# A change to a kernel

A Trainium2 kernel in raw Bass. Each change is traced through the code before it is run; then its result is given, and at the end why.

## The inputs

From the reference program:

~~~python
kernel_name = 'mk_gnn_preln_d1_gnn_r8_4a04e2'
_drawn_inputs = setup_inputs
def setup_inputs(seed: int=0):
    np.random.seed(seed)
    _w = jnp.asarray
    def _rec_inputs():
        import jax
        import jax.numpy as jnp
        _gk = jax.random.key(seed)
        x = -0.0003713 + 1 * jax.random.normal(jax.random.fold_in(_gk, 1), (12500, 128), jnp.float32)
        src = jax.random.randint(jax.random.fold_in(_gk, 2), (200000,), 0, 12500, jnp.int32)
        dst = jnp.minimum((12500 * jax.random.uniform(jax.random.fold_in(_gk, 3), (200000,)) ** 2.0).astype(jnp.int32), 99999)
        _o = jnp.argsort(dst, stable=True)
        src = src[_o]
        dst = dst[_o]
        edge_type_4 = jax.random.randint(jax.random.fold_in(_gk, 12), (200000,), 0, 4, jnp.int32)
        return (x, src, dst, edge_type_4)
    x, src, dst, edge_type_4 = _rec_inputs()
    def _L0_gnn_setup():
        import jax, jax.numpy as jnp
        import numpy as np
        N_NODES = 12500
        N_EDGES = 75000
        IN_FEATS = 128
        OUT_FEATS = 128
        N_ETYPES = 4
        key = jax.random.key(seed)
        k_x, k_ei, k_et, k_w, k_b = jax.random.split(key, 5)
        x = jax.random.normal(k_x, (N_NODES, IN_FEATS), dtype=jnp.float32)
        edge_index = jax.random.randint(k_ei, (2, N_EDGES), 0, N_NODES, dtype=jnp.int64)
        edge_types = jax.random.randint(k_et, (N_EDGES,), 0, N_ETYPES, dtype=jnp.int64)
        W = jax.random.normal(k_w, (N_ETYPES, IN_FEATS, OUT_FEATS), dtype=jnp.float32) * (1.0 / np.sqrt(IN_FEATS))
        b = jax.random.normal(k_b, (N_ETYPES, OUT_FEATS), dtype=jnp.float32) * 0.01
        return {'x': x, 'edge_index': edge_index, 'edge_types': edge_types, 'W': W, 'b': b}
    _L0_gnn_all = _L0_gnn_setup()
    _L0_gnn_in = {k: v for k, v in _L0_gnn_all.items() if k in ('W', 'b')}
    del _L0_gnn_all
    return {'x': x, 'src': src, 'dst': dst, 'edge_type_4': edge_type_4, 'L0_gnn_W': _L0_gnn_in['W'], 'L0_gnn_b': _L0_gnn_in['b']}
def setup_inputs(seed=0):
    import zlib
    import numpy as np
    out = dict(_drawn_inputs(seed))
    spreads = {}
    factors = {'L0_gnn_b': 2.754}
    for name, (base, spread) in spreads.items():
        noise = np.random.default_rng([zlib.crc32(name.encode()), seed]).standard_normal(out[name].shape)
        drawn = base * np.exp(spread * noise) if base else spread * noise
        out[name] = jnp.asarray(drawn.astype(out[name].dtype))
    for name, factor in factors.items():
        out[name] = (out[name] * factor).astype(out[name].dtype)
    return out
~~~

## The kernel

This version passes the check below. Parts that the changes do not touch are left out, as marked.

~~~python
import concourse.bass as bass
import numpy as np
from concourse import mybir
F32 = mybir.dt.float32
I32 = mybir.dt.int32
ALU = mybir.AluOpType
ACT = mybir.ActivationFunctionType
AX = mybir.AxisListType
P = 128
EPS = 1e-5
SB_TILES = 8
SLOTS = 5
BANKS = 4
LAG = 3
EARLY_SBS = 15
EARLY_ROUNDS = 2
GROUP = 14
STATS_STEPS = 7
STORE_TILES = (14, 28, 42, 56, 70, 84, 94)
Y_SLOTS = 7
def gnn_program(nc, x, src, dst, etype, w, b, out, table):
    n_nodes, d = x.shape
    n_edges = src.shape[0]
    n_types = w.shape[0]
    ydim = n_types * d
    node_tiles = -(-n_nodes // P)
    full_node_tiles = n_nodes // P
    node_tail = n_nodes - full_node_tiles * P
# ... lines 29 to 31 left out
    groups = node_tiles // GROUP
    full_chunks = full_edge_tiles // P
    tail_rows = full_edge_tiles - full_chunks * P
    chunks = 2 * groups
    sb_per_chunk = P // SB_TILES
    full_sbs = edge_tiles // SB_TILES
    last_tiles = edge_tiles - full_sbs * SB_TILES
    rounds = (full_sbs - EARLY_SBS) // SLOTS
    early_tiles = EARLY_SBS * SB_TILES
    pad_dst = node_tiles * P - 1
    type_step = 1 << pad_dst.bit_length()
    assert d == P and n_types * P == 512 and node_tiles % GROUP == 0 and GROUP % Y_SLOTS == 0 and GROUP % 2 == 0
    assert BANKS == LAG + 1 and SLOTS > LAG
    assert rounds * SLOTS + EARLY_SBS == full_sbs and last_tiles and edge_tail and node_tail
    assert full_node_tiles % GROUP == GROUP - 1 and full_chunks < chunks and early_tiles <= P and pad_dst >= n_nodes and n_types * type_step < 1 << 24
    def sb(name, shape, dt=F32):
        return nc.alloc_sbuf_tensor(name, shape, dt)
    def ps(name, shape):
        return nc.alloc_psum_tensor(name, shape, F32)
    def sem(name):
        return nc.alloc_semaphore(name)
    acc = sb("acc", [P, node_tiles, d])
    table_row = sb("table_row", [P, chunks, P], I32)
    dst_col = sb("dst_col", [P, chunks, P])
    ident = sb("ident", [P, P])
    node_iota = sb("node_iota", [P, P])
    tile_base = sb("tile_base", [P, node_tiles])
    key_iota = sb("key_iota", [P, n_types, P])
    w_sb = sb("w_sb", [d, n_types, d])
    eps = sb("eps", [P, 1])
    lists = sb("lists", [P, 3 * chunks, P], I32)
# ... lines 63 to 67 left out
    lohi_sb = sb("lohi_sb", [chunks, 2, sb_per_chunk], I32)
    ranges_by_chunk = sb("ranges_by_chunk", [chunks, sb_per_chunk, 4], I32)
    ranges = sb("ranges", [1, chunks, sb_per_chunk * 4], I32)
    order = sb("order", [1, full_sbs + 1])
    store_after = sb("store_after", [1, len(STORE_TILES)], I32)
    bias = sb("bias", [P, ydim])
    stats = sb("stats", [P, GROUP, 6])
# ... lines 75 to 86 left out
    early_x = sb("early_x", [P, early_tiles, d])
# ... lines 88 to 96 left out
    early_onehot = stage[:, key_end:key_end + SB_TILES * P].rearrange("p (t n) -> p t n", n=P)
# ... lines 98 to 100 left out
    h_sums = bias[:, :].rearrange("f (t n) -> f t n", n=P)
    edge_counts = sb("edge_counts", [P, P])
    b_rows = sb("b_rows", [P, d])
    own_messages = sb("messages", [P, SLOTS - 1, SB_TILES, d])
    own_onehot = sb("onehot", [P, SB_TILES, P])
    assert d == P and SLOTS * SB_TILES <= 3 * chunks
    shared = [lists[:, k * SB_TILES:(k + 1) * SB_TILES, :].bitcast(F32) for k in range(SLOTS)]
    messages = [own_messages[:, k, :, :] for k in range(SLOTS - 1)] + [shared[SLOTS - 1]]
    onehots = [own_onehot[:, :, :]] + shared[0:SLOTS - 1]
    ps_y = ps("ps_y", [P, 2, 512])
    ps_sum = ps("ps_sum", [P, BANKS, 512])
    ps_t = ps_sum[:, BANKS - 2:BANKS, :]
    ps_i = ps("ps_i", [P, 4, P])
    ps_node = ps("ps_node", [P, P])
    ps_key = ps_i[:, :, :].rearrange("p t n -> p (t n)")
    loaded_src0 = sem("loaded_src0")
    loaded_first = sem("loaded_first")
    loaded_edges = sem("loaded_edges")
# ... lines 119 to 123 left out
    consts = sem("consts")
    own_steps = sem("own_steps")
# ... lines 126 to 135 left out
    lohi_transposed = sem("lohi_transposed")
    ranges_made = sem("ranges_made")
    ranges_ready = sem("ranges_ready")
    stats_taken = sem("stats_taken")
    mean_var_ready = sem("mean_var_ready")
    std_ready = sem("std_ready")
    rstd_ready = sem("rstd_ready")
    norm_ready = sem("norm_ready")
    h_ready = sem("h_ready")
# ... lines 145 to 159 left out
    e_used = sem("e_used")
# ... lines 161 to 163 left out
    onehot_ready = [sem(f"onehot_ready{half}") for half in range(2)]
    first_half_done = sem("first_half_done")
    pair_done = sem("pair_done")
    pair_added = sem("pair_added")
    store_after_ready = sem("store_after_ready")
    sbs_passed = sem("sbs_passed")
    stored = sem("stored")
    flat_ranges = ranges[:, :, :].rearrange("p c s -> p (c s)")
    flat_rows = table_row[:, :, :].rearrange("p c t -> p (c t)")
    flat_dst = dst_col[:, :, :].rearrange("p c t -> p (c t)")
    flat_acc = acc[:, :, :].rearrange("p n f -> p (n f)")
# ... lines 175 to 180 left out
    max_pairs = full_sbs * node_tiles + node_tiles
    def halves(tiles):
        return (0, -(-tiles // 2)), (-(-tiles // 2), tiles)
    def wait(eng, signal, value):
        if not isinstance(value, int) or value > 0:
            eng.wait_ge(signal, value)
    def load_range(eng, s):
        regs = [eng.alloc_register(f"{eng.engine.name}_{n}_{nc.next_id()}") for n in ("lo", "hi")]
        eng.reg_load(regs, flat_ranges[0:1, bass.ds(s * 4, 2)])
        return (eng.snap(regs[0], min_val=0, max_val=node_tiles - 1),
                eng.snap(regs[1], min_val=1, max_val=node_tiles), regs)
    def counter(eng, name, start=0):
        reg = eng.alloc_register(f"{eng.engine.name}_{name}")
        eng.reg_mov(reg, start)
        return reg, lambda: eng.snap(reg, min_val=start, max_val=max_pairs + start)
    def groups_of(eng, group):
        group(0, False)
        with eng.Fori(1, groups - 1) as g:
            group(g, False)
        group(groups - 1, True)
    with nc.Block() as block:
        @block.sync
        def _(sp):
# ... lines 204 to 220 left out
            def sp_group(g, tiles):
                if tiles:
                    wait(sp, loaded_x_rest, g * 16)
                    at = (g + 2) * GROUP
                    sp.dma_start(flat_acc[:, bass.ds(at * d, tiles * d)].rearrange("p (n f) -> p n f", f=d),
                                 x[bass.ds(at * P, tiles * P), :].rearrange("(n p) f -> p n f", p=P)).then_inc(loaded_x_rest, 16)
                for i in range(GROUP):
                    n = g * GROUP + i
                    sp.wait_ge(y_ready, n + 3)
                    sp.dma_start(table[bass.ds(n * P, P), :], y[:, i % Y_SLOTS, :]).then_inc(y_stored[i % Y_SLOTS], 16)
# ... lines 231 to 234 left out
            with sp.Fori(groups - 2, groups) as g:
                sp_group(g, 0)
            sp.wait_ge(ranges_made, 1)
            sp.dma_start(ranges[:, :, :], ranges_by_chunk[:, :, :].rearrange("c s k -> c (s k)")).then_inc(ranges_ready, 16)
            sp.wait_ge(store_after_ready, 1)
            at = 0
            for n, end in enumerate(STORE_TILES):
                last_touched = sp.value_load(store_after[0:1, n:n + 1], min_val=0, max_val=full_sbs + 1)
                sp.wait_ge(sbs_passed, last_touched + LAG)
                sp.dma_start(out[at * P:end * P, :].rearrange("(n p) f -> p n f", p=P), acc[:, at:end, :]).then_inc(stored, 16)
                at = end
            sp.wait_ge(sbs_passed, full_sbs + 1 + LAG)
            sp.dma_start(out[at * P:full_node_tiles * P, :].rearrange("(n p) f -> p n f", p=P),
                         acc[:, at:full_node_tiles, :]).then_inc(stored, 16)
            sp.dma_start(out[full_node_tiles * P:n_nodes, :], acc[0:node_tail, full_node_tiles, :]).then_inc(stored, 16)
            sp.wait_ge(stored, (len(STORE_TILES) + 2) * 16)
        @block.gpsimd
        def _(pool):
# ... lines 253 to 258 left out
            pool.iota(tile_base[:, :], pattern=[[P, node_tiles]], base=0, channel_multiplier=0,
                      allow_small_or_imprecise_dtypes=True).then_inc(consts, 1)
            pool.iota(key_iota[:, :, :], pattern=[[type_step, n_types], [1, P]], base=0, channel_multiplier=0,
                      allow_small_or_imprecise_dtypes=True).then_inc(consts, 1)
            run = EARLY_ROUNDS * SLOTS
            mixed = EARLY_SBS * (run + 1)
            for part, pattern, base in ((order[:, 0:EARLY_SBS], [[run + 1, EARLY_SBS]], run + 1),
                                        (order[:, EARLY_SBS:mixed].rearrange("p (i m) -> p i m", m=run),
                                         [[run + 1, EARLY_SBS], [1, run]], 1),
                                        (order[:, mixed:full_sbs + 1], [[1, full_sbs + 1 - mixed]], mixed + 1)):
                pool.iota(part, pattern=pattern, base=base, channel_multiplier=0,
                          allow_small_or_imprecise_dtypes=True).then_inc(consts, 1)
            pool.wait_ge(early_cols, 1)
            for t in range(early_tiles):
                pool.indirect_dma_start(early_x[:, t, :], None, x,
                                        bass.IndirectOffsetOnAxis(ap=src_col[:, t:t + 1], axis=0)).then_inc(early_gathered, 16)
            for k in range(Y_SLOTS):
                pool.wait_ge(y_stored[k], 16 * node_tiles // Y_SLOTS)
# ... lines 277 to 290 left out
        def _(act):
# ... lines 292 to 335 left out
            with act.Fori(0, EARLY_SBS) as i:
# ... lines 337 to 340 left out
                for t in range(SB_TILES):
                    nc.scalar.activation(e_h[:, t, :], flat_early[:, bass.ds((i * SB_TILES + t) * d, d)], ACT.Relu,
                                         bias=e_shift[:, t:t + 1], scale=e_rstd[:, t:t + 1]).then_inc(e_h_ready, 1)
                lo, hi, regs = load_range(act, i)
                with act.Fori(lo, hi):
                    p = pair()
                    act.wait_ge(key_onehot_free, p * (SB_TILES // 2) + (SB_TILES // 2 + 2))
                    nc.scalar.copy(h_sums[:, :, :], ps_y[:, 0, :].rearrange("f (t n) -> f t n", n=P))
                    nc.scalar.copy(edge_counts[:, :], ps_y[:, 1, 0:P]).then_inc(h_sums_ready, 1)
# ... lines 350 to 353 left out
        def _(dve):
# ... lines 355 to 424 left out
                    if i in index_steps:
                        index_to_f32(g, index_steps.index(i))
            groups_of(dve, dve_group)
            dve.wait_ge(lohi_transposed, 2)
            for m, op in enumerate((ALU.min, ALU.max)):
                nc.vector.tensor_reduce(lohi_sb[:, m, :], ps_t[0:chunks, m, 0:P].rearrange("c (s t) -> c s t", t=SB_TILES),
                                        AX.X, op).then_inc(own_steps, 1)
            nc.vector.memset(ranges_by_chunk[:, :, :], 0).then_inc(own_steps, 1)
            dve.wait_ge(own_steps, 3)
            nc.vector.tensor_scalar(lohi_sb[:, :, :], lohi_sb[:, :, :], P.bit_length() - 1, None,
                                    ALU.arith_shift_right).then_inc(own_steps, 1)
            dve.wait_ge(own_steps, 4)
            nc.vector.tensor_copy(ranges_by_chunk[:, :, 0], lohi_sb[:, 0, :]).then_inc(own_steps, 1)
            dve.wait_ge(own_steps, 5)
            nc.vector.tensor_scalar_add(ranges_by_chunk[:, :, 1], lohi_sb[:, 1, :], 1.0).then_inc(ranges_made, 1)
            nc.vector.memset(type_mask[:, :, :], 0.0).then_inc(own_steps, 1)
            nc.vector.memset(ps_sum[:, :, 0:d], 0.0).then_inc(pair_added, 1)
            dve.wait_ge(early_transposed, 2)
            nc.vector.tensor_copy(type_col[:, :], ps_i[:, 0, 0:early_tiles]).then_inc(own_steps, 1)
            dve.wait_ge(own_steps, 7)
            dve.wait_ge(index_cols, groups + 1)
            dve.wait_ge(consts, 8)
            nc.vector.scalar_tensor_tensor(out=key_col[:, :], in0=type_col[:, :], scalar=float(type_step),
                                           in1=dst_col[:, 0, 0:early_tiles], op0=ALU.mult, op1=ALU.add).then_inc(own_steps, 1)
            nc.vector.tensor_copy(ps_node[:, :], node_iota[:, :]).then_inc(iotas_in_psum, 1)
            nc.vector.tensor_copy(ps_key, key_iota[:, :, :].rearrange("p t n -> p (t n)")).then_inc(iotas_in_psum, 1)
            dve.wait_ge(own_steps, 8)
            dve.wait_ge(ranges_ready, 16)
            for k in range(Y_SLOTS):
                dve.wait_ge(y_stored[k], 16 * node_tiles // Y_SLOTS)
            los = flat_ranges.rearrange("p (s k) -> p s k", k=4)[:, 0:full_sbs + 1, 0]
            for n, end in enumerate(STORE_TILES):
                nc.vector.scalar_tensor_tensor(out=last_touch[:, n, :], in0=los, scalar=float(end), in1=order[:, :],
                                               op0=ALU.is_lt, op1=ALU.mult).then_inc(own_steps, 1)
            dve.wait_ge(own_steps, 8 + len(STORE_TILES))
            nc.vector.tensor_reduce(store_after[:, :], last_touch[:, :, :], AX.X, ALU.max).then_inc(store_after_ready, 1)
            dve.wait_ge(early_gathered, 16 * early_tiles)
            dve.sem_inc(key_onehot_free, 2)
            dve.wait_ge(iotas_in_psum, 2)
            pair_reg, pair = counter(dve, "pair", 1)
            p_reg, early_count = counter(dve, "early_pair")
            needed_reg = dve.alloc_register("dve_pairs_needed")
            tile_regs = [counter(dve, f"tile_{n}_before")[0] for n in range(1, LAG + 1)]
            def add_sums(q, tile_reg, ahead=0):
                tile = dve.snap(tile_reg, min_val=0, max_val=node_tiles - 1)
                dve.wait_ge(pair_added, q + ahead)
                dve.wait_ge(pair_done, q + ahead)
                at = flat_acc[:, bass.ds(tile * d, d)]
                return nc.vector.tensor_tensor(at, at, ps_sum[:, bass.ds((q + (1 + ahead)) % BANKS, 1), 0:d], ALU.add)
            def superblock(s, home, tiles, early=False):
                lo, hi, regs = load_range(dve, s)
                dve.reg_mov(needed_reg, 1)
                with dve.Fori(lo, hi) as j:
                    q = pair()
                    needed = dve.snap(needed_reg, min_val=1, max_val=max_pairs + LAG)
                    for half, (a, z) in enumerate(halves(tiles)):
                        dve.wait_ge(pair_done if half else first_half_done, needed)
                        nc.vector.scalar_tensor_tensor(
                            out=home[:, a:z, :],
                            in0=ps_node[:, :].unsqueeze(1).broadcast_to([P, z - a, P]),
                            scalar=tile_base[:, bass.ds(j, 1)],
                            in1=flat_dst[:, bass.ds(s * SB_TILES + a, z - a)].unsqueeze(2).broadcast_to([P, z - a, P]),
                            op0=ALU.add, op1=ALU.is_equal).then_inc(onehot_ready[half], 1)
                    if early:
                        p = early_count()
                        for u in range(tiles // 2):
                            dve.wait_ge(key_onehot_free, p * (tiles // 2) + (u + 1))
                            nc.vector.scalar_tensor_tensor(
                                out=key_onehot[:, u % 2, :, :],
                                in0=ps_key.unsqueeze(1).broadcast_to([P, 2, ydim]),
                                scalar=tile_base[:, bass.ds(j, 1)],
                                in1=key_col[:, bass.ds(s * SB_TILES + 2 * u, 2)].unsqueeze(2).broadcast_to([P, 2, ydim]),
                                op0=ALU.add, op1=ALU.is_equal).then_inc(key_onehot_ready, 1)
                        dve.reg_add(p_reg, p_reg, 1)
                    add_sums(q, tile_regs[LAG - 1]).then_inc(pair_added, 1)
                    for n in range(LAG - 1, 0, -1):
                        dve.reg_mov(tile_regs[n], tile_regs[n - 1])
                    dve.reg_mov(tile_regs[0], j)
                    dve.reg_add(needed_reg, pair_reg, LAG)
                    dve.reg_add(pair_reg, pair_reg, 1)
                dve.wait_ge(pair_added, pair())
                dve.sem_inc(sbs_passed, 1)
                for r in regs:
                    dve.free_register(r)
            def early_rows(i):
                for t in range(SB_TILES):
                    nc.vector.bn_stats(e_stats[:, t, :], flat_early[:, bass.ds((i * SB_TILES + t) * d, d)]).then_inc(e_stats_taken, 1)
                dve.wait_ge(e_stats_taken, (i + 1) * SB_TILES)
                dve.wait_ge(e_used, i + 1)
                nc.vector.tensor_tensor(
                    type_mask[:, :, 0:n_types], node_iota[:, 0:n_types].unsqueeze(1).broadcast_to([P, SB_TILES, n_types]),
                    type_col[:, bass.ds(i * SB_TILES, SB_TILES)].unsqueeze(2).broadcast_to([P, SB_TILES, n_types]),
                    ALU.is_equal).then_inc(e_mask_ready, 1)
                for t in range(SB_TILES):
                    nc.vector.bn_aggr(e_mean_var[:, t, :], e_stats[:, t, :]).then_inc(e_mean_var_ready, 1)
            def early_norm(i):
                dve.wait_ge(e_std_ready, i + 1)
                nc.vector.reciprocal(e_rstd[:, :], e_std[:, :]).then_inc(e_rstd_ready, 1)
                dve.wait_ge(e_rstd_ready, i + 1)
                nc.vector.scalar_tensor_tensor(out=e_shift[:, :], in0=e_mean_var[:, :, 0], scalar=-1.0,
                                               in1=e_rstd[:, :], op0=ALU.mult, op1=ALU.mult).then_inc(e_norm_ready, 1)
            with dve.Fori(0, EARLY_SBS) as i:
                s = EARLY_SBS + i * (EARLY_ROUNDS * SLOTS)
                for m in range(EARLY_ROUNDS * SLOTS):
                    superblock(s + m, onehots[m % SLOTS], SB_TILES)
                    if m == LAG:
                        early_rows(i)
                    elif m == 2 * LAG:
                        early_norm(i)
                superblock(i, early_onehot, SB_TILES, early=True)
            with dve.Fori(EARLY_SBS * EARLY_ROUNDS, rounds) as i:
                for k in range(SLOTS):
                    superblock(EARLY_SBS + i * SLOTS + k, onehots[k], SB_TILES)
            superblock(full_sbs, onehots[0], last_tiles)
            last = pair()
            for n in range(LAG):
                add_sums(last, tile_regs[LAG - 1 - n], n).then_inc(pair_added, 1)
            dve.wait_ge(pair_added, last + LAG)
            dve.sem_inc(sbs_passed, LAG)
        @block.tensor
        def _(pe):
# ... lines 546 to 589 left out
            def pairs_done_since(signal):
                pe.wait_ge(pair_done, pe.snap(first_reg, min_val=1, max_val=max_pairs + 1) + (LAG - 1))
                pe.sem_inc(signal, 1)
            def superblock(s, k, tiles, needed, frees):
                lo, hi, regs = load_range(pe, s)
                pe.reg_mov(first_reg, pair_reg)
                with pe.Fori(lo, hi):
                    q = pair()
                    pe.wait_ge(gathered[k], needed)
                    pe.wait_ge(pair_added, q)
                    for half, (a, z) in enumerate(halves(tiles)):
                        pe.wait_ge(onehot_ready[half], q)
                        for t in range(a, z):
                            ins = nc.tensor.matmul(ps_sum[:, bass.ds(q % BANKS, 1), 0:d], onehots[k][:, t, :],
                                                   messages[k][:, t, :], start=(t == 0), stop=(t == tiles - 1))
                        ins.then_inc(pair_done if half else first_half_done, 1)
                    pe.reg_add(pair_reg, pair_reg, 1)
                if frees is not None:
                    pairs_done_since(slot_free[frees])
                for r in regs:
                    pe.free_register(r)
            def early_superblock(i):
                lo, hi, regs = load_range(pe, i)
                pe.reg_mov(first_reg, pair_reg)
                with pe.Fori(lo, hi):
                    q, p = pair(), early_count()
                    pe.wait_ge(e_mask_ready, i + 1)
                    for half, (a, z) in enumerate(halves(SB_TILES)):
                        pe.wait_ge(onehot_ready[half], q)
                        for t in range(a, z):
                            ins = nc.tensor.matmul(ps_y[:, 1, 0:P], type_mask[:, t, :], early_onehot[:, t, :],
                                                   start=(t == 0), stop=(t == SB_TILES - 1))
                        if half == 0:
                            ins.then_inc(first_half_done, 1)
                    pe.wait_ge(e_h_ready, (i + 1) * SB_TILES)
                    for u in range(SB_TILES // 2):
                        pe.wait_ge(key_onehot_ready, p * (SB_TILES // 2) + (u + 1))
                        for t in range(2):
                            ins = nc.tensor.matmul(ps_y[:, 0, :], e_h[:, 2 * u + t, :], key_onehot[:, u % 2, t, :],
                                                   start=(u == 0 and t == 0), stop=(u == SB_TILES // 2 - 1 and t == 1))
                        ins.then_inc(key_onehot_free, 1)
                    pe.wait_ge(pair_added, q)
                    pe.wait_ge(h_sums_ready, p + 1)
                    for t in range(n_types):
                        nc.tensor.matmul(ps_sum[:, bass.ds(q % BANKS, 1), 0:d], h_sums[:, t, :], w_sb[:, t, :],
                                         start=(t == 0), stop=False)
                    nc.tensor.matmul(ps_sum[:, bass.ds(q % BANKS, 1), 0:d], edge_counts[:, :], b_rows[:, :],
                                     start=False, stop=True).then_inc(pair_done, 1)
                    pe.reg_add(pair_reg, pair_reg, 1)
                    pe.reg_add(p_reg, p_reg, 1)
                pairs_done_since(slot_free[SLOTS - 1])
                pe.sem_inc(e_used, 1)
                for r in regs:
                    pe.free_register(r)
            def table_round(i, first_frees):
                for k in range(SLOTS):
                    superblock(EARLY_SBS + i * SLOTS + k, k, SB_TILES, (i + 1) * (16 * SB_TILES), k - 1 if k else first_frees)
            with pe.Fori(0, EARLY_SBS) as i:
                for m in range(EARLY_ROUNDS):
                    table_round(i * EARLY_ROUNDS + m, SLOTS - 1 if m else None)
                early_superblock(i)
            table_round(EARLY_SBS * EARLY_ROUNDS, None)
            with pe.Fori(EARLY_SBS * EARLY_ROUNDS + 1, rounds) as i:
                table_round(i, SLOTS - 1)
            superblock(full_sbs, 0, last_tiles, rounds * 16 * SB_TILES + 16 * last_tiles, None)
_INS = ["x", "src", "dst", "edge_type_4", "L0_gnn_W", "L0_gnn_b"]
def kernel(**inputs):
    import concourse.bacc as _bacc
    from concourse.bass_utils import run_bass_kernel_spmd as _run
    nc = _bacc.Bacc("TRN2", target_bir_lowering=False, num_devices=1)
    arrays, args = {}, []
    for name in _INS:
        a = np.ascontiguousarray(inputs[name])
        arrays[f"in_{name}"] = a
        args.append(nc.dram_tensor(f"in_{name}", a.shape, mybir.dt.from_np(a.dtype), kind="ExternalInput").ap())
    n_nodes, d = inputs["x"].shape
    n_types = inputs["L0_gnn_W"].shape[0]
    args.append(nc.dram_tensor("out", (n_nodes, d), F32, kind="ExternalOutput").ap())
    rows = -(-n_nodes // P) * P
    args.append(nc.dram_tensor("message_table", (rows, n_types * d), F32).ap())
    gnn_program(nc, *args)
    r = _run(nc, [arrays], core_ids=[0])
    return r.results[0]["out"]
~~~

## The check

Each version is built for the chip and then run in the instruction-level simulator with its race detector on. The run must end, and the outputs must be finite and agree with the reference within bounds. A version can fail by a data race, a semaphore race, a deadlock, NaN or inf, wrong values, a read of memory that it has not written, or a refusal by the build. The simulator fills memory that was never written with NaN and refuses most reads of bytes that still belong to an earlier tile.

## Change 1, to the kernel above

~~~diff
--- before.py
+++ after.py
@@ -18,6 +18,8 @@
 STATS_STEPS = 7
 STORE_TILES = (14, 28, 42, 56, 70, 84, 94)
 Y_SLOTS = 7
+OWN_ROUNDS = 2
+TURN = 4
 def gnn_program(nc, x, src, dst, etype, w, b, out, table):
     n_nodes, d = x.shape
     n_edges = src.shape[0]
@@ -38,6 +40,8 @@
     last_tiles = edge_tiles - full_sbs * SB_TILES
     rounds = (full_sbs - EARLY_SBS) // SLOTS
     early_tiles = EARLY_SBS * SB_TILES
+    window_rounds = rounds - OWN_ROUNDS
+    own_sbs = OWN_ROUNDS * SLOTS + 1
     pad_dst = node_tiles * P - 1
     type_step = 1 << pad_dst.bit_length()
     assert d == P and n_types * P == 512 and node_tiles % GROUP == 0 and GROUP % Y_SLOTS == 0 and GROUP % 2 == 0
@@ -50,7 +54,8 @@
         return nc.alloc_psum_tensor(name, shape, F32)
     def sem(name):
         return nc.alloc_semaphore(name)
-    acc = sb("acc", [P, node_tiles, d])
+    assert EARLY_SBS * EARLY_ROUNDS < window_rounds and node_tiles <= early_tiles and d == P
+    acc = sb("acc", [P, node_tiles + 1, d])
     table_row = sb("table_row", [P, chunks, P], I32)
     dst_col = sb("dst_col", [P, chunks, P])
     ident = sb("ident", [P, P])
@@ -68,6 +73,14 @@
     lohi_sb = sb("lohi_sb", [chunks, 2, sb_per_chunk], I32)
     ranges_by_chunk = sb("ranges_by_chunk", [chunks, sb_per_chunk, 4], I32)
     ranges = sb("ranges", [1, chunks, sb_per_chunk * 4], I32)
+    flat_lists = lists[:, :, :].rearrange("p c n -> p (c n)")
+    sbs = chunks * sb_per_chunk
+    shared_words = SLOTS * SB_TILES * P
+    all_ranges = flat_lists[:, 0:sbs * 4]
+    window_lo = flat_lists[:, shared_words:shared_words + sbs].bitcast(F32)
+    window_base = flat_lists[:, shared_words + sbs:shared_words + sbs + SLOTS + 1].bitcast(F32)
+    assert sbs * 4 <= shared_words and shared_words + sbs + SLOTS + 1 <= 3 * chunks * P
+    ranges_row = nc.dram_tensor("ranges_row", (1, sbs * 4), I32).ap()
     order = sb("order", [1, full_sbs + 1])
     store_after = sb("store_after", [1, len(STORE_TILES)], I32)
     bias = sb("bias", [P, ydim])
@@ -103,7 +116,6 @@
     b_rows = sb("b_rows", [P, d])
     own_messages = sb("messages", [P, SLOTS - 1, SB_TILES, d])
     own_onehot = sb("onehot", [P, SB_TILES, P])
-    assert d == P and SLOTS * SB_TILES <= 3 * chunks
     shared = [lists[:, k * SB_TILES:(k + 1) * SB_TILES, :].bitcast(F32) for k in range(SLOTS)]
     messages = [own_messages[:, k, :, :] for k in range(SLOTS - 1)] + [shared[SLOTS - 1]]
     onehots = [own_onehot[:, :, :]] + shared[0:SLOTS - 1]
@@ -112,6 +124,7 @@
     ps_t = ps_sum[:, BANKS - 2:BANKS, :]
     ps_i = ps("ps_i", [P, 4, P])
     ps_node = ps("ps_node", [P, P])
+    x_rows = early_x[:, 0:node_tiles, :]
     ps_key = ps_i[:, :, :].rearrange("p t n -> p (t n)")
     loaded_src0 = sem("loaded_src0")
     loaded_first = sem("loaded_first")
@@ -136,6 +149,16 @@
     lohi_transposed = sem("lohi_transposed")
     ranges_made = sem("ranges_made")
     ranges_ready = sem("ranges_ready")
+    ranges_written = sem("ranges_written")
+    ranges_everywhere = sem("ranges_everywhere")
+    windows_ready = sem("windows_ready")
+    base_made = sem("base_made")
+    acc_cleared = sem("acc_cleared")
+    last_window_added = sem("last_window_added")
+    windows_summed = sem("windows_summed")
+    x_reloaded = sem("x_reloaded")
+    tiles_turned = sem("tiles_turned")
+    tiles_made = sem("tiles_made")
     stats_taken = sem("stats_taken")
     mean_var_ready = sem("mean_var_ready")
     std_ready = sem("std_ready")
@@ -189,6 +212,10 @@
         eng.reg_load(regs, flat_ranges[0:1, bass.ds(s * 4, 2)])
         return (eng.snap(regs[0], min_val=0, max_val=node_tiles - 1),
                 eng.snap(regs[1], min_val=1, max_val=node_tiles), regs)
+    def load_windows(eng, s):
+        regs = [eng.alloc_register(f"{eng.engine.name}_{n}_{nc.next_id()}") for n in ("first", "windows")]
+        eng.reg_load(regs, flat_ranges[0:1, bass.ds(s * 4 + 2, 2)])
+        return regs[0], eng.snap(regs[1], min_val=1, max_val=node_tiles), regs
     def counter(eng, name, start=0):
         reg = eng.alloc_register(f"{eng.engine.name}_{name}")
         eng.reg_mov(reg, start)
@@ -236,14 +263,24 @@
                 sp_group(g, 0)
             sp.wait_ge(ranges_made, 1)
             sp.dma_start(ranges[:, :, :], ranges_by_chunk[:, :, :].rearrange("c s k -> c (s k)")).then_inc(ranges_ready, 16)
+            sp.dma_start(ranges_row.rearrange("a (c m) -> (a c) m", c=chunks), ranges_by_chunk[:, :, :].rearrange("c s k -> c (s k)")
+                         ).then_inc(ranges_written, 16)
+            sp.wait_ge(ranges_written, 16)
+            sp.dma_start(all_ranges, ranges_row.broadcast_to([P, sbs * 4])).then_inc(ranges_everywhere, 16)
+            sp.wait_ge(e_used, EARLY_SBS + 1)
+            for at in range(0, node_tiles, GROUP):
+                tiles = min(GROUP, full_node_tiles - at)
+                sp.dma_start(x_rows[:, at:at + tiles, :], x[at * P:(at + tiles) * P, :].rearrange("(n p) f -> p n f", p=P)
+                             ).then_inc(x_reloaded, 16)
+            sp.dma_start(x_rows[0:node_tail, full_node_tiles, :], x[full_node_tiles * P:n_nodes, :]).then_inc(x_reloaded, 16)
             sp.wait_ge(store_after_ready, 1)
             at = 0
             for n, end in enumerate(STORE_TILES):
-                last_touched = sp.value_load(store_after[0:1, n:n + 1], min_val=0, max_val=full_sbs + 1)
-                sp.wait_ge(sbs_passed, last_touched + LAG)
+                last_touched = sp.value_load(store_after[0:1, n:n + 1], min_val=0, max_val=own_sbs)
+                sp.wait_ge(sbs_passed, last_touched + (1 + LAG))
                 sp.dma_start(out[at * P:end * P, :].rearrange("(n p) f -> p n f", p=P), acc[:, at:end, :]).then_inc(stored, 16)
                 at = end
-            sp.wait_ge(sbs_passed, full_sbs + 1 + LAG)
+            sp.wait_ge(sbs_passed, own_sbs + 1 + LAG)
             sp.dma_start(out[at * P:full_node_tiles * P, :].rearrange("(n p) f -> p n f", p=P),
                          acc[:, at:full_node_tiles, :]).then_inc(stored, 16)
             sp.dma_start(out[full_node_tiles * P:n_nodes, :], acc[0:node_tail, full_node_tiles, :]).then_inc(stored, 16)
@@ -260,14 +297,10 @@
                       allow_small_or_imprecise_dtypes=True).then_inc(consts, 1)
             pool.iota(key_iota[:, :, :], pattern=[[type_step, n_types], [1, P]], base=0, channel_multiplier=0,
                       allow_small_or_imprecise_dtypes=True).then_inc(consts, 1)
-            run = EARLY_ROUNDS * SLOTS
-            mixed = EARLY_SBS * (run + 1)
-            for part, pattern, base in ((order[:, 0:EARLY_SBS], [[run + 1, EARLY_SBS]], run + 1),
-                                        (order[:, EARLY_SBS:mixed].rearrange("p (i m) -> p i m", m=run),
-                                         [[run + 1, EARLY_SBS], [1, run]], 1),
-                                        (order[:, mixed:full_sbs + 1], [[1, full_sbs + 1 - mixed]], mixed + 1)):
-                pool.iota(part, pattern=pattern, base=base, channel_multiplier=0,
-                          allow_small_or_imprecise_dtypes=True).then_inc(consts, 1)
+            first_own = full_sbs + 1 - own_sbs
+            pool.memset(order[:, 0:first_own], 0.0).then_inc(consts, 1)
+            pool.iota(order[:, first_own:full_sbs + 1], pattern=[[1, own_sbs]], base=1, channel_multiplier=0,
+                      allow_small_or_imprecise_dtypes=True).then_inc(consts, 1)
             pool.wait_ge(early_cols, 1)
             for t in range(early_tiles):
                 pool.indirect_dma_start(early_x[:, t, :], None, x,
@@ -341,8 +374,8 @@
                 for t in range(SB_TILES):
                     nc.scalar.activation(e_h[:, t, :], flat_early[:, bass.ds((i * SB_TILES + t) * d, d)], ACT.Relu,
                                          bias=e_shift[:, t:t + 1], scale=e_rstd[:, t:t + 1]).then_inc(e_h_ready, 1)
-                lo, hi, regs = load_range(act, i)
-                with act.Fori(lo, hi):
+                first, windows, regs = load_windows(act, i)
+                with act.Fori(0, windows):
                     p = pair()
                     act.wait_ge(key_onehot_free, p * (SB_TILES // 2) + (SB_TILES // 2 + 2))
                     nc.scalar.copy(h_sums[:, :, :], ps_y[:, 0, :].rearrange("f (t n) -> f t n", n=P))
@@ -425,30 +458,38 @@
                     if i in index_steps:
                         index_to_f32(g, index_steps.index(i))
             groups_of(dve, dve_group)
+            dve.wait_ge(h_ready, node_tiles)
+            nc.vector.memset(acc[:, :, :], 0.0).then_inc(acc_cleared, 1)
             dve.wait_ge(lohi_transposed, 2)
             for m, op in enumerate((ALU.min, ALU.max)):
                 nc.vector.tensor_reduce(lohi_sb[:, m, :], ps_t[0:chunks, m, 0:P].rearrange("c (s t) -> c s t", t=SB_TILES),
                                         AX.X, op).then_inc(own_steps, 1)
             nc.vector.memset(ranges_by_chunk[:, :, :], 0).then_inc(own_steps, 1)
             dve.wait_ge(own_steps, 3)
+            nc.vector.tensor_copy(ranges_by_chunk[:, :, 2], lohi_sb[:, 0, :]).then_inc(own_steps, 1)
+            nc.vector.tensor_tensor(ranges_by_chunk[:, :, 3], lohi_sb[:, 1, :], lohi_sb[:, 0, :], ALU.subtract).then_inc(own_steps, 1)
+            dve.wait_ge(own_steps, 5)
             nc.vector.tensor_scalar(lohi_sb[:, :, :], lohi_sb[:, :, :], P.bit_length() - 1, None,
                                     ALU.arith_shift_right).then_inc(own_steps, 1)
-            dve.wait_ge(own_steps, 4)
+            nc.vector.tensor_scalar(ranges_by_chunk[:, :, 3], ranges_by_chunk[:, :, 3], P.bit_length() - 1, None,
+                                    ALU.arith_shift_right).then_inc(own_steps, 1)
+            dve.wait_ge(own_steps, 7)
             nc.vector.tensor_copy(ranges_by_chunk[:, :, 0], lohi_sb[:, 0, :]).then_inc(own_steps, 1)
-            dve.wait_ge(own_steps, 5)
-            nc.vector.tensor_scalar_add(ranges_by_chunk[:, :, 1], lohi_sb[:, 1, :], 1.0).then_inc(ranges_made, 1)
+            nc.vector.tensor_scalar_add(ranges_by_chunk[:, :, 1], lohi_sb[:, 1, :], 1.0).then_inc(own_steps, 1)
+            dve.wait_ge(own_steps, 9)
+            nc.vector.tensor_scalar_add(ranges_by_chunk[:, :, 3], ranges_by_chunk[:, :, 3], 1.0).then_inc(ranges_made, 1)
             nc.vector.memset(type_mask[:, :, :], 0.0).then_inc(own_steps, 1)
             nc.vector.memset(ps_sum[:, :, 0:d], 0.0).then_inc(pair_added, 1)
             dve.wait_ge(early_transposed, 2)
             nc.vector.tensor_copy(type_col[:, :], ps_i[:, 0, 0:early_tiles]).then_inc(own_steps, 1)
-            dve.wait_ge(own_steps, 7)
+            dve.wait_ge(own_steps, 11)
             dve.wait_ge(index_cols, groups + 1)
-            dve.wait_ge(consts, 8)
+            dve.wait_ge(consts, 7)
             nc.vector.scalar_tensor_tensor(out=key_col[:, :], in0=type_col[:, :], scalar=float(type_step),
                                            in1=dst_col[:, 0, 0:early_tiles], op0=ALU.mult, op1=ALU.add).then_inc(own_steps, 1)
             nc.vector.tensor_copy(ps_node[:, :], node_iota[:, :]).then_inc(iotas_in_psum, 1)
             nc.vector.tensor_copy(ps_key, key_iota[:, :, :].rearrange("p t n -> p (t n)")).then_inc(iotas_in_psum, 1)
-            dve.wait_ge(own_steps, 8)
+            dve.wait_ge(own_steps, 12)
             dve.wait_ge(ranges_ready, 16)
             for k in range(Y_SLOTS):
                 dve.wait_ge(y_stored[k], 16 * node_tiles // Y_SLOTS)
@@ -456,35 +497,53 @@
             for n, end in enumerate(STORE_TILES):
                 nc.vector.scalar_tensor_tensor(out=last_touch[:, n, :], in0=los, scalar=float(end), in1=order[:, :],
                                                op0=ALU.is_lt, op1=ALU.mult).then_inc(own_steps, 1)
-            dve.wait_ge(own_steps, 8 + len(STORE_TILES))
+            dve.wait_ge(own_steps, 12 + len(STORE_TILES))
             nc.vector.tensor_reduce(store_after[:, :], last_touch[:, :, :], AX.X, ALU.max).then_inc(store_after_ready, 1)
+            dve.wait_ge(ranges_everywhere, 16)
+            nc.vector.tensor_copy(window_lo, all_ranges.rearrange("p (s k) -> p s k", k=4)[:, :, 2]).then_inc(windows_ready, 1)
             dve.wait_ge(early_gathered, 16 * early_tiles)
             dve.sem_inc(key_onehot_free, 2)
+            dve.wait_ge(windows_ready, 1)
+            dve.wait_ge(acc_cleared, 1)
             dve.wait_ge(iotas_in_psum, 2)
             pair_reg, pair = counter(dve, "pair", 1)
             p_reg, early_count = counter(dve, "early_pair")
             needed_reg = dve.alloc_register("dve_pairs_needed")
-            tile_regs = [counter(dve, f"tile_{n}_before")[0] for n in range(1, LAG + 1)]
-            def add_sums(q, tile_reg, ahead=0):
-                tile = dve.snap(tile_reg, min_val=0, max_val=node_tiles - 1)
+            column_reg, _ = counter(dve, "column")
+            column_regs = [counter(dve, f"column_{n}_before")[0] for n in range(1, LAG + 1)]
+            def add_sums(q, before, ahead=0):
+                column = dve.snap(before, min_val=0, max_val=node_tiles * P - 1)
                 dve.wait_ge(pair_added, q + ahead)
                 dve.wait_ge(pair_done, q + ahead)
-                at = flat_acc[:, bass.ds(tile * d, d)]
+                at = flat_acc[:, bass.ds(column, P)]
                 return nc.vector.tensor_tensor(at, at, ps_sum[:, bass.ds((q + (1 + ahead)) % BANKS, 1), 0:d], ALU.add)
-            def superblock(s, home, tiles, early=False):
-                lo, hi, regs = load_range(dve, s)
+            def make_onehot(s, home, tiles, base):
+                needed = dve.snap(needed_reg, min_val=1, max_val=max_pairs + LAG)
+                for half, (a, z) in enumerate(halves(tiles)):
+                    dve.wait_ge(pair_done if half else first_half_done, needed)
+                    nc.vector.scalar_tensor_tensor(
+                        out=home[:, a:z, :],
+                        in0=ps_node[:, :].unsqueeze(1).broadcast_to([P, z - a, P]),
+                        scalar=base,
+                        in1=flat_dst[:, bass.ds(s * SB_TILES + a, z - a)].unsqueeze(2).broadcast_to([P, z - a, P]),
+                        op0=ALU.add, op1=ALU.is_equal).then_inc(onehot_ready[half], 1)
+            def next_pair(q):
+                add_sums(q, column_regs[LAG - 1]).then_inc(pair_added, 1)
+                for n in range(LAG - 1, 0, -1):
+                    dve.reg_mov(column_regs[n], column_regs[n - 1])
+                dve.reg_mov(column_regs[0], column_reg)
+                dve.reg_add(needed_reg, pair_reg, LAG)
+                dve.reg_add(pair_reg, pair_reg, 1)
+            def superblock(s, home, base_at, tiles, early=False):
+                first, windows, regs = load_windows(dve, s)
+                dve.reg_mov(column_reg, first)
                 dve.reg_mov(needed_reg, 1)
-                with dve.Fori(lo, hi) as j:
+                with dve.Fori(0, windows) as j:
                     q = pair()
-                    needed = dve.snap(needed_reg, min_val=1, max_val=max_pairs + LAG)
-                    for half, (a, z) in enumerate(halves(tiles)):
-                        dve.wait_ge(pair_done if half else first_half_done, needed)
-                        nc.vector.scalar_tensor_tensor(
-                            out=home[:, a:z, :],
-                            in0=ps_node[:, :].unsqueeze(1).broadcast_to([P, z - a, P]),
-                            scalar=tile_base[:, bass.ds(j, 1)],
-                            in1=flat_dst[:, bass.ds(s * SB_TILES + a, z - a)].unsqueeze(2).broadcast_to([P, z - a, P]),
-                            op0=ALU.add, op1=ALU.is_equal).then_inc(onehot_ready[half], 1)
+                    base = window_base[:, base_at:base_at + 1]
+                    nc.vector.tensor_tensor(base, window_lo[:, bass.ds(s, 1)], tile_base[:, bass.ds(j, 1)], ALU.add).then_inc(base_made, 1)
+                    dve.wait_ge(base_made, q)
+                    make_onehot(s, home, tiles, base)
                     if early:
                         p = early_count()
                         for u in range(tiles // 2):
@@ -492,20 +551,46 @@
                             nc.vector.scalar_tensor_tensor(
                                 out=key_onehot[:, u % 2, :, :],
                                 in0=ps_key.unsqueeze(1).broadcast_to([P, 2, ydim]),
-                                scalar=tile_base[:, bass.ds(j, 1)],
+                                scalar=base,
                                 in1=key_col[:, bass.ds(s * SB_TILES + 2 * u, 2)].unsqueeze(2).broadcast_to([P, 2, ydim]),
                                 op0=ALU.add, op1=ALU.is_equal).then_inc(key_onehot_ready, 1)
                         dve.reg_add(p_reg, p_reg, 1)
-                    add_sums(q, tile_regs[LAG - 1]).then_inc(pair_added, 1)
-                    for n in range(LAG - 1, 0, -1):
-                        dve.reg_mov(tile_regs[n], tile_regs[n - 1])
-                    dve.reg_mov(tile_regs[0], j)
-                    dve.reg_add(needed_reg, pair_reg, LAG)
-                    dve.reg_add(pair_reg, pair_reg, 1)
+                    next_pair(q)
+                    dve.reg_add(column_reg, column_reg, P)
+                for r in regs:
+                    dve.free_register(r)
+            def own_superblock(s, home, tiles):
+                lo, hi, regs = load_range(dve, s)
+                dve.reg_mov(needed_reg, 1)
+                with dve.Fori(lo, hi) as j:
+                    q = pair()
+                    make_onehot(s, home, tiles, tile_base[:, bass.ds(j, 1)])
+                    dve.reg_mul(column_reg, j, P)
+                    next_pair(q)
                 dve.wait_ge(pair_added, pair())
                 dve.sem_inc(sbs_passed, 1)
                 for r in regs:
                     dve.free_register(r)
+            def finish_windows():
+                last = pair()
+                for n in range(LAG):
+                    column = dve.snap(column_regs[LAG - 1 - n], min_val=0, max_val=node_tiles * P - 1)
+                    dve.wait_ge(pair_done, last + n)
+                    wait(dve, last_window_added, n)
+                    at = flat_acc[:, bass.ds(column, P)]
+                    nc.vector.tensor_tensor(at, at, ps_sum[:, bass.ds((last + (1 + n)) % BANKS, 1), 0:d], ALU.add).then_inc(last_window_added, 1)
+                dve.wait_ge(pair_added, last)
+                dve.wait_ge(last_window_added, LAG)
+                nc.vector.memset(ps_sum[:, :, 0:d], 0.0).then_inc(windows_summed, 1)
+                dve.wait_ge(x_reloaded, (groups + 1) * 16)
+                for c, at in enumerate(range(0, node_tiles, TURN)):
+                    end = min(at + TURN, node_tiles)
+                    dve.wait_ge(tiles_turned, end)
+                    nc.vector.tensor_tensor(acc[:, at:end, :], x_rows[:, at:end, :],
+                                            ps_y[:, c % 2, 0:(end - at) * P].rearrange("p (n f) -> p n f", f=d), ALU.add).then_inc(tiles_made, 1)
+                dve.wait_ge(windows_summed, 1)
+                dve.wait_ge(tiles_made, -(-node_tiles // TURN))
+                dve.sem_inc(sbs_passed, 1)
             def early_rows(i):
                 for t in range(SB_TILES):
                     nc.vector.bn_stats(e_stats[:, t, :], flat_early[:, bass.ds((i * SB_TILES + t) * d, d)]).then_inc(e_stats_taken, 1)
@@ -526,19 +611,23 @@
             with dve.Fori(0, EARLY_SBS) as i:
                 s = EARLY_SBS + i * (EARLY_ROUNDS * SLOTS)
                 for m in range(EARLY_ROUNDS * SLOTS):
-                    superblock(s + m, onehots[m % SLOTS], SB_TILES)
+                    superblock(s + m, onehots[m % SLOTS], m % SLOTS, SB_TILES)
                     if m == LAG:
                         early_rows(i)
                     elif m == 2 * LAG:
                         early_norm(i)
-                superblock(i, early_onehot, SB_TILES, early=True)
-            with dve.Fori(EARLY_SBS * EARLY_ROUNDS, rounds) as i:
+                superblock(i, early_onehot, SLOTS, SB_TILES, early=True)
+            with dve.Fori(EARLY_SBS * EARLY_ROUNDS, window_rounds) as i:
                 for k in range(SLOTS):
-                    superblock(EARLY_SBS + i * SLOTS + k, onehots[k], SB_TILES)
-            superblock(full_sbs, onehots[0], last_tiles)
+                    superblock(EARLY_SBS + i * SLOTS + k, onehots[k], k, SB_TILES)
+            finish_windows()
+            with dve.Fori(window_rounds, rounds) as i:
+                for k in range(SLOTS):
+                    own_superblock(EARLY_SBS + i * SLOTS + k, onehots[k], SB_TILES)
+            own_superblock(full_sbs, onehots[0], last_tiles)
             last = pair()
             for n in range(LAG):
-                add_sums(last, tile_regs[LAG - 1 - n], n).then_inc(pair_added, 1)
+                add_sums(last, column_regs[LAG - 1 - n], n).then_inc(pair_added, 1)
             dve.wait_ge(pair_added, last + LAG)
             dve.sem_inc(sbs_passed, LAG)
         @block.tensor
@@ -590,8 +679,12 @@
             def pairs_done_since(signal):
                 pe.wait_ge(pair_done, pe.snap(first_reg, min_val=1, max_val=max_pairs + 1) + (LAG - 1))
                 pe.sem_inc(signal, 1)
-            def superblock(s, k, tiles, needed, frees):
-                lo, hi, regs = load_range(pe, s)
+            def superblock(s, k, tiles, needed, frees, own):
+                if own:
+                    lo, hi, regs = load_range(pe, s)
+                else:
+                    first, hi, regs = load_windows(pe, s)
+                    lo = 0
                 pe.reg_mov(first_reg, pair_reg)
                 with pe.Fori(lo, hi):
                     q = pair()
@@ -600,8 +693,11 @@
                     for half, (a, z) in enumerate(halves(tiles)):
                         pe.wait_ge(onehot_ready[half], q)
                         for t in range(a, z):
-                            ins = nc.tensor.matmul(ps_sum[:, bass.ds(q % BANKS, 1), 0:d], onehots[k][:, t, :],
-                                                   messages[k][:, t, :], start=(t == 0), stop=(t == tiles - 1))
+                            still, moves = messages[k][:, t, :], onehots[k][:, t, :]
+                            if own:
+                                still, moves = moves, still
+                            ins = nc.tensor.matmul(ps_sum[:, bass.ds(q % BANKS, 1), 0:d], still, moves,
+                                                   start=(t == 0), stop=(t == tiles - 1))
                         ins.then_inc(pair_done if half else first_half_done, 1)
                     pe.reg_add(pair_reg, pair_reg, 1)
                 if frees is not None:
@@ -609,9 +705,9 @@
                 for r in regs:
                     pe.free_register(r)
             def early_superblock(i):
-                lo, hi, regs = load_range(pe, i)
+                first, windows, regs = load_windows(pe, i)
                 pe.reg_mov(first_reg, pair_reg)
-                with pe.Fori(lo, hi):
+                with pe.Fori(0, windows):
                     q, p = pair(), early_count()
                     pe.wait_ge(e_mask_ready, i + 1)
                     for half, (a, z) in enumerate(halves(SB_TILES)):
@@ -631,9 +727,9 @@
                     pe.wait_ge(pair_added, q)
                     pe.wait_ge(h_sums_ready, p + 1)
                     for t in range(n_types):
-                        nc.tensor.matmul(ps_sum[:, bass.ds(q % BANKS, 1), 0:d], h_sums[:, t, :], w_sb[:, t, :],
+                        nc.tensor.matmul(ps_sum[:, bass.ds(q % BANKS, 1), 0:d], w_sb[:, t, :], h_sums[:, t, :],
                                          start=(t == 0), stop=False)
-                    nc.tensor.matmul(ps_sum[:, bass.ds(q % BANKS, 1), 0:d], edge_counts[:, :], b_rows[:, :],
+                    nc.tensor.matmul(ps_sum[:, bass.ds(q % BANKS, 1), 0:d], b_rows[:, :], edge_counts[:, :],
                                      start=False, stop=True).then_inc(pair_done, 1)
                     pe.reg_add(pair_reg, pair_reg, 1)
                     pe.reg_add(p_reg, p_reg, 1)
@@ -641,17 +737,26 @@
                 pe.sem_inc(e_used, 1)
                 for r in regs:
                     pe.free_register(r)
-            def table_round(i, first_frees):
+            def table_round(i, first_frees, own=False):
                 for k in range(SLOTS):
-                    superblock(EARLY_SBS + i * SLOTS + k, k, SB_TILES, (i + 1) * (16 * SB_TILES), k - 1 if k else first_frees)
+                    superblock(EARLY_SBS + i * SLOTS + k, k, SB_TILES, (i + 1) * (16 * SB_TILES), k - 1 if k else first_frees, own)
+            def turn_tiles():
+                pe.wait_ge(windows_summed, 1)
+                for n in range(node_tiles):
+                    wait(pe, tiles_made, n // TURN - 1)
+                    nc.tensor.transpose(ps_y[:, n // TURN % 2, n % TURN * P:(n % TURN + 1) * P], acc[:, n, :], ident[:, :]
+                                        ).then_inc(tiles_turned, 1)
             with pe.Fori(0, EARLY_SBS) as i:
                 for m in range(EARLY_ROUNDS):
                     table_round(i * EARLY_ROUNDS + m, SLOTS - 1 if m else None)
                 early_superblock(i)
             table_round(EARLY_SBS * EARLY_ROUNDS, None)
-            with pe.Fori(EARLY_SBS * EARLY_ROUNDS + 1, rounds) as i:
+            with pe.Fori(EARLY_SBS * EARLY_ROUNDS + 1, window_rounds) as i:
                 table_round(i, SLOTS - 1)
-            superblock(full_sbs, 0, last_tiles, rounds * 16 * SB_TILES + 16 * last_tiles, None)
+            turn_tiles()
+            with pe.Fori(window_rounds, rounds) as i:
+                table_round(i, SLOTS - 1, True)
+            superblock(full_sbs, 0, last_tiles, rounds * 16 * SB_TILES + 16 * last_tiles, None, True)
 _INS = ["x", "src", "dst", "edge_type_4", "L0_gnn_W", "L0_gnn_b"]
 def kernel(**inputs):
     import concourse.bacc as _bacc
~~~

### Trace

1. Hunks in order.
- Constants: `OWN_ROUNDS`, `TURN`, `window_rounds`, `own_sbs`.
- `acc` grows by one tile.
- `all_ranges`, `window_lo` and `window_base` are carved from `lists`; `ranges_row` is in DRAM; `x_rows` aliases `early_x`; ten semaphores are new.
- SP: broadcasts the ranges, reloads x, shifts the store waits by 1.
- Pool: `order` becomes a memset plus one iota.
- ACT and DVE use `load_windows`; range building grows; `acc` is cleared; windows begin at the lowest dst.
- `finish_windows` and `turn_tiles` turn the transposed sums. PE swaps matmul operands outside the own superblocks.

2. Sizes. node_tiles = 98, full 97, tail 84, groups 7. edge_tiles = 1563, full_sbs = 195, last_tiles = 3, rounds = 36, chunks = 14, sbs = 224. window_rounds = 34 and own_sbs = 11. Own superblocks are 15+34*5 = 185 to 194, plus 195. The asserts hold: 30 < 34, 98 <= 120, 896 <= 5120, and 5120+224+6 = 5350 <= 42*128 = 5376.

3. Does a window overrun `acc`? The count is ((hi-lo)>>7)+1, so the column lo+128j is at most hi <= 12499, and the slice ends at or below 12627, under 99*128 = 12672. Keys: base+127 <= 12626 < 16384, so one type's window never reaches the next type's keys.

4. `own_steps`. Two reduces and a memset give 3; the copy and subtract 5; the two shifts 7; columns 0 and 1 give 9, then the last add signals `ranges_made`. The memset of `type_mask` is 10, `type_col` 11, `key_col` 12. Waits 3, 5, 7, 9, 11, 12 and 12+7 match. The in-place shift of `lohi_sb` follows the wait at 5, so the copy and subtract have read it.

5. `consts`. Three `order` iotas become one memset and one iota, so 8 becomes 7, matching `dve.wait_ge(consts, 7)`. `order` is 0 on 0:185 and 1..11 on 185:196, so it is all written. Hidden waits on `consts` cannot be checked.

6. `acc` clear. `dve.wait_ge(h_ready, node_tiles)` precedes the memset. Who increments `h_ready`, and by how much, is in omitted code (`make_h`); the name and the per-tile y counts suggest one per tile. No printed line contradicts it. All 99 tiles are cleared, padding included, and `acc_cleared` is awaited before the loops.

7. Bytes in `lists`. `all_ranges` is words 0 to 895, inside `shared[0]` = `onehots[1]`. SP writes it after `ranges_written` reaches 16; DVE copies it after `ranges_everywhere`, and `windows_ready` is awaited before DVE writes `onehots[1]`. Gathers into `messages[4]` use words 4096 to 5119; `window_lo` starts at 5120. Could SP overwrite rows 0 to 6 before the readers of `lists` have read them? SP follows `ranges_made`, which follows `lohi_transposed` and the whole group loop on DVE; the readers' lines are left out, so this rests open. `window_lo` is written after `index_cols` reaches groups+1 and after `early_transposed`.

8. `window_base`. `base_made` counts one per window pair and pair q begins at 1, so waiting for q sees this pair's write before the pointer scalar is read. That covers the stale-scalar hazard which the Trainium skill's Vector engine page measures for an unsynchronised read. A second window of one superblock overwrites the slot after DVE's own reads with no wait. That is write after read, and the hazard measured there is the opposite one. Densest spacing near the end is about 8.5 edges per node, so 1024 edges span about 120 nodes: nearly every superblock has one window, and a slot recurs pairs later.

9. Operand orientation. Window matmul: stationary `messages` (edge x feature), moving onehot (edge x node), giving feature x node. Early: `w_sb` stationary with `h_sums` moving gives output feature x node, and `b_rows` with `edge_counts` likewise. Own: the swap gives node x feature. `acc` holds matching layouts on both sides of the turn.

10. Lagged adds. `needed = q + LAG` after pair q shows that `pair_done` carries a starting LAG. At `finish_windows`, last = L, `pair_added` = L, and the final `pair_done` is L+2. The adds n = 0,1,2 wait L, L+1, L+2 and read banks (L+1)%4, (L+2)%4, (L+3)%4, the pairs L-3, L-2, L-1, at `column_regs[2]`, `[1]`, `[0]`. Overlapping columns are serialised by `last_window_added`. The memset follows all three.
Do the first three own pairs add stale columns? They read zeroed banks (L+1)%4 and on, so they add 0. PE rewrites such a bank only after `pair_added` L+1, that is, after DVE's add. `pair_done` >= L is already met, so no deadlock.

11. The turn. PE waits `windows_summed`, then puts four fp32 transposes in a bank of `ps_y`. Tiles 0-3 go to bank 0, 4-7 to bank 1; tiles 8-11 wait `tiles_made` >= 1, which is bank 0's reader. The last, tiles 96-97, is c = 24 in bank 0 and waits 23. DVE overwrites `acc[:, at:end]` only after `tiles_turned` reaches end, so PE has read it. DVE reads one bank while PE writes the other, so the collision rule in the Trainium skill's PSUM page is kept. ACT's last `ps_y` read precedes `h_sums_ready`, which PE awaited.

12. Reload. `e_used` reaches 16 only if one initial increment exists; the passing wait `e_used, i + 1` at i = 0, before PE's first increment, demands it. `pairs_done_since` covers only earlier pairs; does it leave `early_x` in use? PE already passed `e_h_ready` and `e_mask_ready` for that superblock, so ACT and bn_stats have read it. Seven DMAs plus the tail make 8*16 = (groups+1)*16. At at=84, tiles = 13. Rows 84 up of tile 97 keep gathered finite data and are not stored.
SP waits for PE, and DVE waits for this reload only after the windows, so there is no cycle.

13. Stores. `sbs_passed` is 1 after the turn, then 11 own increments, then 3: 15 = own_sbs+1+LAG. For last touch m, the wait is m+1+LAG; each superblock has at least one pair, so the lagged add is counted. With m = 0 the wait is 4, so three own superblocks, and the zero adds, have passed.

14. Builder. `reg_mul` on a loop value is new; the printed code already uses `reg_mov(..., j)` and `reg_add`. `acc` grows 512 bytes a partition; the total cannot be formed. Semaphores gain ten.

15. Weighing. No fault follows from the printed lines. The riskiest new access is `acc` changing layout under PE and DVE, closed by `dve.wait_ge(tiles_turned, end)` and `pe.wait_ge(windows_summed, 1)`. Left open are the unseen readers of `lists` and the count of `h_ready`. The forecast is a pass.

Verdict before the run: it passes the check (chance of passing: 77 in 100).

### Result

The version failed with a data race.

~~~text
RaceCondition: Single-core race (core 0)
READ(acc) without proper synchronization with prior op WRITE(acc) which is DVE instruction #1456, but this READ is only synchronized with DVE instructions through #1453.
Prior Instruction I-7972 : DVE TensorTensor out=[dt.float32@acc_set:R[DVE_tmp_7975][[12672, 128], [1, 128]]] in=[dt.float32@acc_set:R[DVE_tmp_7975][[12672, 128], [1, 128]], dt.float32@ps_sum_set:R[DVE_tmp_7985][[2048, 128], [1, 128]]] op=AluOpType.add  update:S[pair_added]++1
Current Instruction I-8002 : DVE TensorTensor out=[dt.float32@acc_set:R[DVE_tmp_8005][[12672, 128], [1, 128]]] in=[dt.float32@acc_set:R[DVE_tmp_8005][[12672, 128], [1, 128]], dt.float32@ps_sum_set:R[DVE_tmp_8015][[2048, 128], [1, 128]]] op=AluOpType.add  update:S[last_window_added]++1
~~~

## Trying a fix

The message names a READ of `acc` by I-8002, the add in `finish_windows` that increments `last_window_added`. The prior WRITE, I-7972, is DVE #1456: the last window pair's add, incrementing `pair_added`. The reader is synchronised only through #1453, consistent with that pair's `base` add, which is awaited; two onehots and the `acc` add follow. That last add raises `pair_added` to `last`, but `dve.wait_ge(pair_added, last)` stands after the loop. At n = 0, `wait(dve, last_window_added, n)` emits nothing, and `pair_done` orders only PE. The change introduced this late wait; step 10 of the trace credits `last_window_added`, which orders only the three new adds. A repair can await `last` before the first add. Other printed `acc` adds wait on `pair_added` first.

~~~diff
--- before.py
+++ after.py
@@ -574,4 +574,5 @@
             def finish_windows():
                 last = pair()
+                dve.wait_ge(pair_added, last)
                 for n in range(LAG):
                     column = dve.snap(column_regs[LAG - 1 - n], min_val=0, max_val=node_tiles * P - 1)
@@ -580,5 +581,4 @@
                     at = flat_acc[:, bass.ds(column, P)]
                     nc.vector.tensor_tensor(at, at, ps_sum[:, bass.ds((last + (1 + n)) % BANKS, 1), 0:d], ALU.add).then_inc(last_window_added, 1)
-                dve.wait_ge(pair_added, last)
                 dve.wait_ge(last_window_added, LAG)
                 nc.vector.memset(ps_sum[:, :, 0:d], 0.0).then_inc(windows_summed, 1)
~~~

The moved wait counts the initial memset and every window add, so the first closing add follows the last `acc` write; `last_window_added` orders the other two. No increment or tile is added, and all counted increments come earlier on DVE, so it cannot deadlock. The turn, the x reload and the own superblocks may not have been reached yet, so a second fault could show there. Their printed waits and counts hold, which makes a pass likely. Chance of passing: 83 in 100.

The patched version passed the check.

The run confirms that the moved wait closes the race and that the turn, the reload and the own superblocks behind it pass; the patched version was not run on a chip. It cures the fault and keeps the rest of the change. "Other printed `acc` adds wait on `pair_added` first" is too wide: the turn's add writes `acc` after `tiles_turned`. "`pair_done` orders only PE" is too narrow: it also carries the `pair_added` counts that PE awaited, but those reach `last - 1` at most, so the last window add stays uncovered. Restoring `dve.wait_ge(pair_added, pair())` in `superblock` would also order it.

## Why change 1 failed

A later VectorE add on the same bytes needs a wait on the earlier VectorE add's completion or an explicit drain between them, even on one engine. The message shows the check's rule, and the Trainium skill's Vector engine page agrees: DRAIN does not make a same-engine read-after-write safe. Before the change, `add_sums` put that wait ahead of each final add. Consecutive windows start about 120 nodes apart, so 128 columns likely overlap the tail; a chip could lose sums there.

The trace in hindsight. Step 10 went wrong. It wrote "last = L, `pair_added` = L" as a state already reached, and "Overlapping columns are serialised by `last_window_added`". That semaphore orders the three final adds among themselves; the add from the loop's final pair was never set against n = 0.

The printed order showed it: the failing version waits after the loop, while `add_sums` waits first, and the diff also drops the window superblocks' `dve.wait_ge(pair_added, pair())`. Step 8 had cited the same-engine hazard for the pointer scalar without carrying it to `acc`.

Step 8 also calls the spacing near the end "densest"; about 8.5 edges per node is the sparsest stretch of the sorted dst that the window superblocks cover, so windows are widest apart there. Its figure of about 120 nodes a superblock stands. Step 15's "No fault follows from the printed lines" is false for the same reason, and its forecast of a pass fell with step 10.

To carry over. When accumulating adds whose bytes may overlap move to a new semaphore, check that the first add of the new sequence still waits for the last add of the old one, even on the same VectorE queue, and that the wait stands before the add.
